# A change to a kernel

A Trainium2 kernel in raw Bass for eight cores. Each change is traced through the code before it is run; then its result is given, and at the end why.

## The inputs

From the reference program:

~~~python
kernel_name = 'mk_prb_d1_jaxref_4096_8fb84b'
def setup_inputs(seed: int = 0):
    np.random.seed(seed)
    _w = jnp.asarray
    def _L0_attn_setup():
        import jax, jax.numpy as jnp
        import numpy as np
        EMB = 4096
        HEADS = 32
        SCALE = 4
        D = EMB // HEADS
        HKV = HEADS // SCALE
        B, S = (2, 2048)
        key = jax.random.key(seed)
        ks = jax.random.split(key, 7)
        std = 0.02
        return {'x': jax.random.normal(ks[0], (B, S, EMB), jnp.float32), 'Wq': jax.random.normal(ks[1], (EMB, D, HEADS), jnp.float32) * std, 'bq': jnp.zeros((D, HEADS), jnp.float32), 'Wk': jax.random.normal(ks[2], (EMB, D, HKV), jnp.float32) * std, 'bk': jnp.zeros((D, HKV), jnp.float32), 'Wv': jax.random.normal(ks[3], (EMB, D, HKV), jnp.float32) * std, 'bv': jnp.zeros((D, HKV), jnp.float32)}
    _L0_attn_in = _L0_attn_setup()
    def _L0_ffn_setup():
        import jax, jax.numpy as jnp
        import numpy as np
        SCALING = 32.0 / 16.0
        def _dequantize(qweight, scales, zeros):
            high = (qweight >> 4).astype(jnp.float32)
            low = (qweight & 15).astype(jnp.float32)
            O, half = qweight.shape
            w = jnp.stack([high, low], axis=-1).reshape(O, half * 2)
            return w * scales.astype(jnp.float32)[:, None] + zeros.astype(jnp.float32)[:, None]
        key = jax.random.key(seed)
        ks = jax.random.split(key, 6)
        B, S, IN, OUT, R = (4, 2048, 4096, 4096, 16)
        x = jax.random.normal(ks[0], (B, S, IN), dtype=jnp.float32)
        qweight = jax.random.randint(ks[1], (OUT, IN // 2), 0, 256, dtype=jnp.int32)
        scales = (jax.random.uniform(ks[2], (OUT,), dtype=jnp.float32) * 0.01 + 0.0001).astype(jnp.float16)
        zeros = (jax.random.normal(ks[3], (OUT,), dtype=jnp.float32) * 0.05).astype(jnp.float16)
        lora_A = jax.random.normal(ks[4], (R, IN), dtype=jnp.float32) * (1.0 / np.sqrt(IN))
        lora_B = jax.random.normal(ks[5], (OUT, R), dtype=jnp.float32) * 0.01
        return {'x': x, 'qweight': qweight, 'scales': scales, 'zeros': zeros, 'lora_A': lora_A, 'lora_B': lora_B}
    _L0_ffn_in = _L0_ffn_setup()
    _d = {
        "L0_attn_x": _L0_attn_in["x"],
        "L0_attn_Wq": _L0_attn_in["Wq"],
        "L0_attn_bq": _L0_attn_in["bq"],
        "L0_attn_Wk": _L0_attn_in["Wk"],
        "L0_attn_bk": _L0_attn_in["bk"],
        "L0_attn_Wv": _L0_attn_in["Wv"],
        "L0_attn_bv": _L0_attn_in["bv"],
        "L0_ffn_qweight": _L0_ffn_in["qweight"],
        "L0_ffn_scales": _L0_ffn_in["scales"],
        "L0_ffn_zeros": _L0_ffn_in["zeros"],
        "L0_ffn_lora_A": _L0_ffn_in["lora_A"],
        "L0_ffn_lora_B": _L0_ffn_in["lora_B"],
    }
    _x0 = _d["L0_attn_x"]
    _d["L0_attn_x"] = jax.random.normal(jax.random.fold_in(jax.random.key(seed), 1), (1, 16384, 4096), dtype=_x0.dtype)
    del _x0
    return _d
~~~

## The kernel

This version passes the check below. Parts that the changes do not touch are left out, as marked.

~~~python
import numpy as np
import ml_dtypes
from contextlib import ExitStack
import concourse.bass as bass
import concourse.mybir as mybir
import concourse.bass_utils as _bu
from concourse.bass_utils import run_bass_kernel_spmd
if not getattr(_bu, "_ldw_patched", False):
    _orig_run_command = _bu.run_command
    def _run_command_ldw(cmd, *a, **kw):
        try:
            cmd = ["--enable-ldw-opt=true" if c == "--enable-ldw-opt=false" else c
# ... lines 13 to 21 left out
FP8 = mybir.dt.float8e4
I32 = mybir.dt.int32
U8 = mybir.dt.uint8
# ... lines 25 to 29 left out
TOKC = 2048
MT = TOKC // 128
KT = 32
# ... lines 33 to 38 left out
XS = 512.0
DENSE = (NU - MT) * KT
# ... lines 41 to 46 left out
def hit(s, off, period, n):
    q, r = divmod(s - off, period)
# ... lines 49 to 116 left out
LAST_AT = {OUT_AT[MT - 1, i // 2] + 3 + 5 * (i % 2): u for i, u in enumerate(LAST)}
# ... lines 118 to 140 left out
def build_program():
    nc = bass.Bass("TRN2", target_bir_lowering=False)
    xin = nc.dram_tensor("xin", [TOKC, 4096], F32, kind="ExternalInput").ap()
    wq = nc.dram_tensor("wq", [8192, 2048], F32, kind="ExternalInput").ap()
    wk = nc.dram_tensor("wk", [256, 16384], F32, kind="ExternalInput").ap()
    wv = nc.dram_tensor("wv", [256, 16384], F32, kind="ExternalInput").ap()
    qt = nc.dram_tensor("qt", [8192, 1024], I32, kind="ExternalInput").ap()
    aaug = nc.dram_tensor("aaug", [128, 544], F32, kind="ExternalInput").ap()
# ... lines 149 to 160 left out
    wqs_d = nc.dram_tensor("wqs_d", [256, 16384], BF16, kind="Internal").ap()
# ... lines 162 to 164 left out
    bd = nc.dram_tensor("bd", [1, 2048], BF16, kind="Internal").ap()
    od = nc.dram_tensor("od", [TOKC, 1152], F32, kind="Internal").ap()
    ogd = nc.dram_tensor("ogd", [TOKC, 1024], BF16, kind="Internal").ap()
    with ExitStack() as ctx:
        psum = lambda *a: ctx.enter_context(nc.psum_tensor(*a))
        XB = 16512
        TB = XB + 131072
        def sb(name, shape, dtype, off):
# ... lines 173 to 180 stand in the diff
        l1p = sb("l1p", [128, 128], F32, TB + 79872)
        sums = sb("sums", [128, 17], F32, TB + 81248)
        abf = sb("abf", [128, KT, 17], BF16, TB + 16384)
        tl = sb("tl", [128, 2, 512], F32, TB + 18432)
        xrl = sb("xrl", [128, 4, 512], F32, TB + 24576)
        xt0 = sb("xt0", [128, 4096], F32, TB + 32768)
        xt1 = sb("xt1", [128, 4096], F32, TB + 49152)
        xns = sb("xns", [128, 4096], BF16, TB + 65536)
        scl = sb("scl", [128, 512], F16, TB + 73728)
        bzl = sb("bzl", [128, 512], BF16, TB + 74752)
# ... lines 191 to 198 stand in the diff
        kbd = sb("kbd", [128, 4, 128], BF16, TB + 8704)
        qbd = sb("qbd", [128, 4, 128], BF16, TB + 9728)
        sel = sb("sel", [128, 4, 128], BF16, TB + 10752)
        et = sb("et", [128, 2048], BF16, TB + 11776)
# ... lines 203 to 205 left out
        ffw = sb("ffw", [128, 3, 4, 2048], U8, TB + 24576)
        raw = sb("raw", [128, 2, 1024], U8, TB + 49152)
# ... lines 208 to 211 left out
        fy = [sb(f"fy{i}", [128, 512], F32, TB + off) for i, off in
              enumerate((71680, 73728, 51200, 53248))]
        fz = [sb(f"fz{i}", [128, 512], F32, TB + off) for i, off in
              enumerate((0, 2048, 4096, 6144, 11776, 13824, 15872))]
# ... lines 216 to 222 left out
        stats = sb("stats", [128, 8, 6], F32, TB + 80992)
# ... lines 224 to 226 left out
        ogl = sb("ogl", [128, 2, 128], BF16, TB + 81248)
        pd = [psum("pd0", [128, 512], F32), psum("pd1", [128, 512], F32),
              psum("pd2", [128, 512], F32)]
        pa = psum("pa", [128, 512], F32)
# ... lines 231 to 237 stand in the diff
            return sems[-1]
        s_cst = sem("cst")
        s_br = sem("br")
# ... lines 241 to 247 stand in the diff
        s_yl = [sem(f"yl{i}") for i in range(4)]
        s_st = sem("st")
        s_sq = sem("sq")
        s_eps = sem("eps")
        s_rs = sem("rs")
        s_xn = sem("xn")
        s_tp = sem("tp")
        s_tv = sem("tv")
        s_ta = sem("ta")
        s_wl = [sem(f"wl{i}") for i in range(6)]
        s_wr = sem("wr")
# ... lines 259 to 265 stand in the diff
        s_wst = [sem("wst0"), sem("wst1")]
        s_abf = sem("abf")
        s_ones = sem("ones")
        s_lz = sem("lz")
        s_l1 = sem("l1")
        s_lp = sem("lp")
        s_ls = sem("ls")
        s_l1e = sem("l1e")
        s_rl = [sem(f"rl{i}") for i in range(8)]
        s_raw = [sem("raw0"), sem("raw1")]
        s_dq = sem("dq")
# ... lines 277 to 279 left out
        s_main = sem("main")
        s_t1 = sem("t1")
        s_l2 = sem("l2")
        s_t2 = sem("t2")
        s_xr = [sem("xr0"), sem("xr1"), sem("xr2")]
        s_add = sem("add")
# ... lines 286 to 311 left out
        for i, s_ in enumerate(sems):
            [nc.sync, nc.scalar, nc.vector, nc.tensor, nc.gpsimd][i % 5].sem_clear(s_)
        nc.all_engine_barrier()
        def oct_free(e, o):
            blk_i, part = divmod(o, 4)
            if part < 3:
                e.wait_ge(s_wr, 3 * blk_i + part + 1)
# ... lines 319 to 326 stand in the diff
            if u < MT:
                e.wait_ge(s_yl[u % 4], 16 * (u // 4 + 1))
            else:
                e.wait_ge(s_y[u % 3], 16 * nth(u, 3))
# ... lines 331 to 333 left out
        def sp_prog(e):
# ... lines 335 to 348 left out
                    wq_load(i + 2)
                if i % 2 == 1:
                    wq_store(i // 2)
            def y_store(u):
# ... lines 353 to 376 stand in the diff
            e.wait_ge(s_wl[3], 16)
# ... lines 378 to 383 stand in the diff
            e.wait_ge(s_wst[1], 16 * 16)
# ... lines 385 to 392 stand in the diff
                    e.wait_ge(s_B, 8 * (b - 1))
                for dst, src in ((kst, kd), (qst, qd)):
                    rows = src[b * 64:(b + 1) * 64, :].rearrange(
                        "(s t) (g d) -> (t g) s d", s=4, g=8)
# ... lines 397 to 405 left out
            def x_load(u):
# ... lines 407 to 409 left out
                e.dma_start(out=xr[:, u % 3, :],
                            in_=xin[m * 128:(m + 1) * 128, nb * 512:(nb + 1) * 512]
# ... lines 412 to 415 left out
            for s in range(-LEAD, DENSE + TAIL):
# ... lines 417 to 419 left out
                if nb is not None and nb >= 2:
                    if nb >= 3:
                        e.wait_ge(s_t1, 16 * (nb - 1))
                    e.dma_start(out=sc[:, nb % 2, :],
                                in_=scin[:, nb * 512:(nb + 1) * 512].to_broadcast([128, 512])
# ... lines 425 to 472 left out
        def pe_prog(e):
            def turn(m):
                for q in range(4):
                    e.wait_ge(s_xn, 2 * m + 1 + q // 2)
                    if m >= 1:
                        e.wait_ge(s_tv if q < 2 else s_ta, 2 * (m - 1) + q % 2 + 1)
                    for t in range(8):
                        k = 8 * q + t
                        ins = e.transpose(pt[q][:, t * 128:(t + 1) * 128],
                                          xns[:, k * 128:(k + 1) * 128], ident)
                    ins.then_inc(s_tp, 1)
            def bank0(u):
                b = (u + 2) % 3
                return ps[:, b * 512:(b + 1) * 512]
            def bank_free(n):
                if n < 3:
                    e.wait_ge(s_t2, MT - 2 + n)
                elif n == 3:
                    e.wait_ge(s_l1e, MT)
                else:
                    p = n - 4
                    if p < 32:
                        e.wait_ge(s_kq, p + 1)
                    elif p < 64:
                        e.wait_ge(s_ve, p - 31)
                    else:
                        e.wait_ge(s_kq, p - 31)
# ... lines 500 to 502 left out
            def low_rank_0(u):
                e.wait_ge(s_t1, u + 1)
                e.wait_ge(s_l1e, u + 1)
                if u == 0:
# ... lines 507 to 551 stand in the diff
                        oo = 4 * blk_i + o
                        if mg == 0:
                            oct_ready(oo)
                        for mm in range(4):
                            m = 4 * mg + mm
                            n = 16 * blk_i + m
                            if o == 0:
                                bank_free(n)
                            for kk in range(8):
                                k = 8 * o + kk
                                ins = e.matmul(ps[:, mm * 512:(mm + 1) * 512],
                                               xnT[:, k, m * 128:(m + 1) * 128],
                                               ring[:, (oo + 4) % 6 * 8 + kk, :],
                                               start=(k == 0), stop=(k == KT - 1))
                            if o == 3:
                                ins.then_inc(s_dm, 1)
                            if n == 1 and o == 0:
                                low_rank_0(MT - 1)
                        if mg == 3 and o < 3:
                            ins.then_inc(s_wr, 1)
            def dense_heads(blk_i):
                for tg in range(4):
                    for o in range(4):
                        oo = 4 * blk_i + o
                        if tg == 0:
                            oct_ready(oo)
                        for ct in range(4):
                            if o == 0:
                                bank_free(16 * blk_i + 4 * tg + ct)
                            for kk in range(8):
                                k = 8 * o + kk
                                ins = e.matmul(ps[:, ct * 512:(ct + 1) * 512],
                                               ring[:, (oo + 4) % 6 * 8 + kk,
                                                    ct * 128:(ct + 1) * 128],
                                               xnT[:, k, tg * 512:(tg + 1) * 512],
                                               start=(k == 0), stop=(k == KT - 1))
                            if o == 3:
                                ins.then_inc(s_dm, 1)
                        if tg == 3 and o < 3:
                            ins.then_inc(s_wr, 1)
# ... lines 592 to 597 left out
            def dense(s):
# ... lines 599 to 606 left out
                if c == 0 and q == 0:
                    if u >= MT + 3:
                        e.wait_ge(s_t2, u - 2)
                    else:
                        e.wait_ge(s_tv, 2 * MT)
                        e.wait_ge(s_ta, 2 * MT)
                if m == 0 and q == 0:
                    e.wait_ge(s_dq, 8 * nb + c + 1)
                k = 2 * c + q % 2 + 16 * (q // 2)
                hb = 2 * nb - 1 + c // 4
                ins = e.matmul(pd[u % 3][:, :], xnT[:, k, m * 128:(m + 1) * 128],
                               ffw[:, hb % 3, c % 4, q * 512:(q + 1) * 512].bitcast(FP8),
                               start=(c == 0 and q == 0), stop=(c == 7 and q == 3),
                               skip_group_check=True)
                if c == 7 and q == 3:
                    ins.then_inc(s_main, 1)
                elif m == 15 and q == 3 and c < 4:
                    ins.then_inc(s_fr, 1)
            def low_rank(u):
# ... lines 626 to 629 left out
                e.matmul(pd[u % 3][:, :], l1b[0:17, m * 128:(m + 1) * 128], bz[:, nb % 2, :],
                         start=True, stop=True, skip_group_check=True).then_inc(s_l2, 1)
            def scores(H):
# ... lines 633 to 636 left out
                else:
                    e.wait_ge(s_kq, 64)
                for j in (2 * hh, 2 * hh + 1):
                    ins = e.matmul(ps[:, j * 512:(j + 1) * 512],
                                   qst[32 * j:32 * j + 32, (g // 4) % 2, g % 4, :],
                                   kbd[32 * j:32 * j + 32].rearrange("p i e -> p (i e)"),
                                   start=True, stop=True, skip_group_check=True)
                ins.then_inc(s_A, 1)
            def turn_max(H):
                hh = H % 2
                e.wait_ge(s_mx, H + 1)
                e.matmul(ps[:, hh * 1024:hh * 1024 + 128], mx[:, hh, :], ident,
                         start=True, stop=True, skip_group_check=True).then_inc(s_mt, 1)
            def scores_t(H):
# ... lines 651 to 653 left out
                for j in (2 * hh, 2 * hh + 1):
                    e.matmul(ps[:, j * 512:(j + 1) * 512],
                             kst[32 * j:32 * j + 32, (g // 4) % 2, g % 4, :],
                             qbd[32 * j:32 * j + 32].rearrange("p i e -> p (i e)"),
                             start=True, stop=False, skip_group_check=True)
                if H == 0:
                    e.wait_ge(s_sel, 16)
                for i in range(4):
                    for j in (2 * hh, 2 * hh + 1):
                        ins = e.matmul(ps[:, j * 512 + i * 128:j * 512 + (i + 1) * 128],
                                       sel[32 * j:32 * j + 32, i, :], mts[32 * j:32 * j + 32, :],
                                       start=False, stop=True, skip_group_check=True)
                ins.then_inc(s_B, 1)
            def values(H):
                g, hh = divmod(H, 2)
                m = g // 8
                e.wait_ge(s_ex, H + 1)
                if H % 16 == 0:
                    e.wait_ge(s_v[m % 2], 32 * (m // 2 + 1))
                if hh == 0:
                    if g == 0:
                        e.wait_ge(s_zero, 2)
                        e.wait_ge(s_ones, 1)
                    else:
                        e.wait_ge(s_ev, g)
                for j in (2 * hh, 2 * hh + 1):
                    for i in range(4):
                        t = 4 * j + i
                        ins = e.matmul(pa[32 * i:32 * i + 9, j * 128:(j + 1) * 128],
                                       vt[:, m % 2, :, (g % 8) * 16 + t],
                                       et[:, t * 128:(t + 1) * 128],
                                       start=True, stop=True, skip_group_check=True)
                ins.then_inc(s_av, 1)
# ... lines 687 to 693 stand in the diff
                    if 1 <= k <= NH:
                        scores_t(k - 1)
                H = hit(s, S0 + AT_MT, HP, NH)
                if H is not None:
# ... lines 698 to 702 left out
        def dve_prog(e):
            def tile_stats(m, parts=None):
                if m >= 1:
                    e.wait_ge(s_st, 3 * m)
                for j in range(8):
# ... lines 708 to 715 stand in the diff
                e.wait_ge(s_st, 3 * m + 2)
                if m >= 1:
                    e.wait_ge(s_xn, 2 * m)
                e.wait_ge(s_sq, m + 1)
                e.reciprocal(rstd[:, 0:1], std).then_inc(s_st, 1)
                e.wait_ge(s_st, 3 * m + 3)
                e.tensor_scalar(rstd[:, 1:2], mv[:, 0:1], rstd[:, 0:1], -1.0, ALU.mult,
                                ALU.mult).then_inc(s_rs, 1)
            def tile_evict(m):
                for q in range(2):
                    e.wait_ge(s_tp, 4 * m + q + 1)
                    e.tensor_copy(xnT[:, 8 * q:8 * q + 8, m * 128:(m + 1) * 128],
                                  pt[q].rearrange("p (k t) -> p k t", k=8)).then_inc(s_tv, 1)
# ... lines 729 to 739 stand in the diff
                e.tensor_tensor(wraw[:, i % 2, 0:1024], wraw[:, i % 2, 0:1024],
                                wraw[:, i % 2, 1024:2048], ALU.add).then_inc(s_ws1, 1)
            def wq_sum2(i):
                q = i // 2
                e.wait_ge(s_ws1, i + 1)
                if i % 2 == 0 and q >= 2:
                    e.wait_ge(s_wst[q % 2], 16 * (q // 2))
                e.tensor_tensor(wsum[:, q % 2, i % 2, :], wraw[:, i % 2, 0:512],
# ... lines 748 to 754 stand in the diff
                                ALU.bitwise_and).then_inc(s_dq, 1)
            def split(n, half):
                nb, c = divmod(n, 8)
                hb = 2 * nb - 1 + c // 4
                src = raw[:, n % 2, :]
                if half == 1:
                    e.tensor_scalar(ffw[:, hb % 3, c % 4, 1024:2048], src, 15, None,
                                    ALU.bitwise_and).then_inc(s_dq, 1)
# ... lines 763 to 766 left out
                elif c < 4:
                    if nb >= 3:
                        e.wait_ge(s_main, 16 * (nb - 1))
# ... lines 770 to 773 left out
                e.tensor_scalar(ffw[:, hb % 3, c % 4, 0:1024], src, 4, None,
                                ALU.logical_shift_right)
            def parts_evict(m):
                e.wait_ge(s_l1, m + 1)
                if m >= 1:
                    e.wait_ge(s_ls, m)
                e.tensor_copy(l1p, ps[:, 1536:1664]).then_inc(s_lp, 1)
            def lora_evict(m):
                if m == 0:
                    e.wait_ge(s_cst, 80)
                    e.wait_ge(s_lz, 3)
                e.wait_ge(s_ls, m + 1)
                e.tensor_scalar(l1b[0:17, m * 128:(m + 1) * 128], ps[0:17, 1664:1792], lsc[:, 0:1],
                                None, ALU.mult).then_inc(s_l1e, 1)
            def scale_0(u):
                e.wait_ge(s_main, u + 1)
                if u == 0:
                    e.wait_ge(s_scl, 16)
                if u >= 2:
                    e.wait_ge(s_add, u - 1)
                b = (u + 2) % 3
                e.tensor_tensor(tl[:, u % 2, :], ps[:, b * 512:(b + 1) * 512], scl,
                                ALU.mult).then_inc(s_t1, 1)
            def add_low_0(u):
                e.wait_ge(s_l2, u + 1)
                e.wait_ge(s_t1, u + 1)
# ... lines 800 to 837 stand in the diff
            e.wait_ge(s_zero, 2)
            i = 0
            for mg in range(8):
                for _ in range(3 if mg else 0):
# ... lines 842 to 863 left out
            def row_max(H):
# ... lines 865 to 867 left out
                e.reduce_max(dst, ps[:, hh * 1024:(hh + 1) * 1024].rearrange(
                    "p (j i e) -> p j i e", j=2, i=4), axis=AX.X).then_inc(s_mx, 1)
            def max_rows(H):
# ... lines 871 to 875 left out
                mt = ps[p0:p0 + 64, hh * 1024:hh * 1024 + 128]
                e.tensor_copy(mts[p0:p0 + 64, :], mt).then_inc(s_r, 1)
            def scale(u):
                nb, m = divmod(u, MT)
                e.wait_ge(s_main, u + 1)
# ... lines 881 to 884 left out
                e.tensor_tensor(tt[:, u % 2, :], pd[u % 3][:, :], sc[:, nb % 2, :],
                                ALU.mult).then_inc(s_t1, 1)
            def add_low(u):
                e.wait_ge(s_l2, u + 1)
                e.wait_ge(s_t1, u + 1)
                e.tensor_tensor(tt[:, u % 2, :], pd[u % 3][:, :], tt[:, u % 2, :],
                                ALU.add).then_inc(s_t2, 1)
# ... lines 892 to 894 left out
            def attn_out(m, i):
# ... lines 896 to 903 left out
                e.tensor_tensor(og.rearrange("p (d h) -> p d h", h=8)[:, d, :],
                                ods[:, 0:8, d].rearrange("p h d -> p d h"),
                                ods[:, 8, d].unsqueeze(2).broadcast_to([128, 32, 8]),
                                ALU.mult).then_inc(s_og, 1)
            for s in range(DENSE + TAIL):
                H = hit(s, S0 + 1, HP, NH)
                if H is not None:
                    row_max(H)
                H = hit(s, S0 + AT_MT + 1, HP, NH)
# ... lines 913 to 925 left out
        def act_prog(e):
# ... lines 927 to 930 left out
            e.dma_start(out=sums, in_=sumin).then_inc(s_cst, 16)
            e.dma_start(out=bks, in_=bkin.rearrange("o (p c) -> p (o c)", p=128)
                        ).then_inc(s_br, 16)
            e.dma_start(out=bqs, in_=bqin.rearrange("o (j p c) -> p (o j) c", j=4, p=128)
                        ).then_inc(s_br, 16)
# ... lines 936 to 942 stand in the diff
                e.wait_ge(s_st, 3 * m + 2)
                e.activation(std, mv[:, 1:2], AF.Sqrt, bias=epsc,
                             scale=1.0 / (XS * XS)).then_inc(s_sq, 1)
                e.wait_ge(s_rs, m + 1)
# ... lines 947 to 953 stand in the diff
                    e.wait_ge(s_tp, 4 * m + q + 1)
                    e.activation(xnT[:, 8 * q:8 * q + 8, m * 128:(m + 1) * 128],
                                 pt[q].rearrange("p (k t) -> p k t", k=8),
                                 AF.Identity).then_inc(s_ta, 1)
            def kq_store(n):
                blk_i, r = divmod(n, 16)
# ... lines 960 to 966 stand in the diff
            for n in range(32, 64):
                vb, r = divmod(n - 32, 16)
                tg, ct = divmod(r, 4)
# ... lines 970 to 980 stand in the diff
                hh = H % 2
                e.wait_ge(s_B, H + 1)
                if H >= 2:
                    e.wait_ge(s_av, H - 1)
                e.activation(et[:, hh * 1024:(hh + 1) * 1024],
                             ps[:, hh * 1024:(hh + 1) * 1024], AF.Exp,
                             scale=INVSQ / (XS * XS)).then_inc(s_ex, 1)
# ... lines 988 to 999 left out
            for s in range(DENSE + TAIL):
                H = hit(s, S0 + HP + 1, HP, NH)
# ... lines 1002 to 1009 left out
            for i, u in enumerate(LAST):
                stored(e, u)
                e.dma_start(out=fz[i], in_=out_rows(u)).then_inc(s_zl[i], 16)
            for i, u in enumerate(LAST):
                e.wait_ge(s_zx, i + 1)
                e.dma_start(out=out_rows(u), in_=fz[i]).then_inc(s_zs, 16)
            e.wait_ge(s_zs, 16 * len(LAST))
        def pool_prog(e):
            e.memset(epsc, EPS / (XS * XS)).then_inc(s_eps, 1)
# ... lines 1019 to 1025 stand in the diff
                if o < 16:
                    src, nb = (wk, blk_i) if blk_i < 2 else (wv, blk_i - 2)
                else:
                    src, nb = wqs_d, blk_i - 4
                    for i in range(2):
                        e.wait_ge(s_wst[i], 16 * (8 * nb + 2 * part + 2))
                e.dma_start(out=ring[:, a * 8:(a + 1) * 8, :].rearrange("p k n -> p (k n)"),
                            in_=src[nb * 128:(nb + 1) * 128, part * 4096:(part + 1) * 4096]
                            ).then_inc(s_wl[o % 6], 16)
# ... lines 1035 to 1063 stand in the diff
                    e.wait_ge(s_xn, 2 * (MT - 1))
                    e.wait_ge(s_cp, MT - 1)
                    octet(0)
                    octet(1)
                if m == MT:
# ... lines 1069 to 1076 stand in the diff
            octet(4)
            for i in range(4):
                e.wait_ge(s_yl[i], 64)
            octet(5)
            for o in range(6, 24):
# ... lines 1082 to 1085 left out
            def raw_load(n):
                if n >= 2:
                    e.wait_ge(s_dq, n - 1)
                e.dma_start(out=raw[:, n % 2, :],
                            in_=qt[n * 128:(n + 1) * 128, :]).then_inc(s_raw[n % 2], 16)
# ... lines 1091 to 1105 left out
            def diagonal(g, dst, src, prior, prior_n):
# ... lines 1107 to 1110 left out
                e.tensor_tensor(dst, src[:, b % 2, g % 4, :].unsqueeze(1).broadcast_to([128, 4, 128]),
                                mask[:, 0:4].unsqueeze(2).broadcast_to([128, 4, 128]),
                                ALU.mult).then_inc(s_kb, 1)
            def add_x(u):
                nb, m = divmod(u, MT)
                e.wait_ge(s_xr[u % 3], 16 * nth(u, 3))
                if direct(u):
# ... lines 1118 to 1125 left out
                    e.tensor_tensor(y, y, a.unsqueeze(2).broadcast_to([128, 128, 4]),
                                    ALU.add).then_inc(s_add, 1)
                    e.wait_ge(s_add, ADDS[u] - 1)
                e.wait_ge(s_t2, u + 1)
                e.tensor_tensor(xr[:, u % 3, :], xr[:, u % 3, :], tt[:, u % 2, :],
                                ALU.add).then_inc(s_add, 1)
            def add_og(u):
# ... lines 1133 to 1137 left out
                e.tensor_tensor(y, y, og[:, nb * 128:(nb + 1) * 128].unsqueeze(2).broadcast_to(
                    [128, 128, 4]), ALU.add).then_inc(s_fx, 1)
            def add_last(u):
# ... lines 1141 to 1145 left out
                e.tensor_tensor(y, y, og[:, nb * 128:(nb + 1) * 128].unsqueeze(2).broadcast_to(
                    [128, 128, 4]), ALU.add).then_inc(s_zx, 1)
# ... lines 1148 to 1172 left out
def _host_layouts(Wq, bq, Wk, bk, Wv, bv, qweight, lora_A, lora_B):
# ... lines 1174 to 1191 left out
    return dict(wq=np.ascontiguousarray(wq_t), wk=np.ascontiguousarray(wk_t),
                wv=np.ascontiguousarray(wv_t), bqin=np.ascontiguousarray(bq_p),
                bkin=np.ascontiguousarray(bk_p), bvin=np.ascontiguousarray(bv_p),
                qt=np.ascontiguousarray(qt_t), aaug=np.ascontiguousarray(aaug_t),
                lorabt=np.ascontiguousarray(lora_B.T))
def _constants():
# ... lines 1198 to 1203 left out
    lsc = np.full((17, 1), 2.0 / XS, dtype=np.float32)
    lsc[16] = 1.0 / XS
    sums = (p[:, None] % 32 == np.arange(17)[None, :]).astype(np.float32)
    return dict(sumin=sums, identin=np.eye(128, dtype=BF), maskin=mask.astype(BF),
                selin=sel.reshape(128, 512).astype(BF), lscin=lsc)
def kernel(L0_attn_x, L0_attn_Wq, L0_attn_bq, L0_attn_Wk, L0_attn_bk, L0_attn_Wv,
# ... lines 1210 to 1221 left out
    for core in range(NCORES):
        m = dict(shared)
        m["xin"] = np.ascontiguousarray(x2[core * TOKC:(core + 1) * TOKC])
# ... lines 1225 to 1229 left out
~~~

## The check

Each version is built for the chip and then run in the instruction-level simulator with its race detector on. The run must end, and the outputs must be finite and agree with the reference within bounds. A version can fail by a data race, a semaphore race, a deadlock, NaN or inf, wrong values, a read of memory that it has not written, or a refusal by the build. The simulator fills memory that was never written with NaN and refuses most reads of bytes that still belong to an earlier tile. The race detector takes semaphore waits and drains, with what follows from them, as order. Queue order serves between TensorE's matmuls and transposes, except in the row-tile case below; on another engine it does not order a compute instruction's write after an earlier compute instruction's read, whatever the distance. It also counts as data races, when nothing orders them, two engines on one PSUM bank and 32-partition quadrant, reads included; two matmuls from different row tiles of one tiling mode into one bank and quadrant; and two Pool instructions in which different Q7 cores both read or both write the same 16 partitions, the cores being counted from each operand's start partition. A wait on an engine's compute instruction covers its earlier compute instructions. Most reads of SBUF or PSUM bytes last written under another tensor's name are refused, padding included.

## Change 1, to the kernel above

~~~diff
--- before.py
+++ after.py
@@ -173,8 +173,9 @@
             return nc.alloc_sbuf_tensor_at(name, shape, dtype, offset=off).ap()
         xnT = sb("xnT", [128, KT, TOKC], BF16, XB)
         ffw0 = sb("ffw0", [128, 2, 4, 2048], U8, TB)
-        rawl = [sb(f"rawl{i}", [128, 1024], U8, TB + off) for i, off in
-                enumerate([17472 + 1024 * i for i in range(6)] + [28672, 29696])]
+        rawl = sb("rawl", [128, KT, 4096], U8, XB)[:, 16:24, 2048:3072]
+        xts = sb("xts", [128, KT, 1024], F32, XB)
+        xt2, xt3 = xts[:, 0:8, 512:1024], xts[:, 8:16, 512:1024]
         bqs = sb("bqs", [128, 4, 8], F32, TB + 80640)
         bks = sb("bks", [128, 8], F32, TB + 80768)
         bsum = sb("bsum", [128, 2, 8], BF16, TB + 80800)
@@ -191,8 +192,8 @@
         ring = sb("ring", [128, 48, 512], BF16, TB)
         wraw = sb("wraw", [128, 2, 2048], F32, TB + 49152)
         wsum = sb("wsum", [128, 2, 2, 512], BF16, TB + 65536)
-        bias = sb("bias", [128, 4, 512], BF16, TB + 69632)
-        stg = sb("stg", [128, 2, 512], BF16, TB + 73728)
+        bias = sb("bias", [128, 2, 512], BF16, TB + 69632)
+        stg = sb("stg", [128, 4, 512], BF16, TB + 71680)
         kst = sb("kst", [128, 2, 4, 128], BF16, TB)
         qst = sb("qst", [128, 2, 4, 128], BF16, TB + 2048)
         vt = sb("vt", [128, 2, 9, 128], BF16, TB + 4096)
@@ -231,7 +232,13 @@
         ps = psum("ps", [128, 2048], F32)
         pt = [pd[0][:].bitcast(BF16), pd[1][:].bitcast(BF16), pd[2][:].bitcast(BF16),
               pa[:].bitcast(BF16)]
-        xt = [xt0, xt1]
+        xt01 = [xt0.rearrange("p (k n) -> p k n", k=8), xt1.rearrange("p (k n) -> p k n", k=8)]
+        def xt(m):
+            return (xt2, xt3)[m - 2] if m in (2, 3) else xt01[m % 2]
+        def x_sem(m):
+            return s_x[m] if m in (2, 3) else s_x[m % 2]
+        def x_cnt(m):
+            return 16 * (1 if m < 4 else m // 2)
         sems = []
         def sem(name):
             sems.append(ctx.enter_context(nc.semaphore("s_" + name)))
@@ -241,7 +248,7 @@
         s_bias = sem("bias")
         s_bst = sem("bst")
         s_bl = sem("bl")
-        s_x = [[sem(f"x{i}{j}") for j in range(4)] for i in range(2)]
+        s_x = [[sem(f"x{i}{j}") for j in range(4)] for i in range(4)]
         s_cp = sem("cp")
         s_scl = sem("scl")
         s_bzl = sem("bzl")
@@ -259,7 +266,7 @@
         s_dm = sem("dm")
         s_kq = sem("kq")
         s_ve = sem("ve")
-        s_sg = [sem("sg0"), sem("sg1")]
+        s_sg = [sem(f"sg{i}") for i in range(4)]
         s_wa = [sem("wa0"), sem("wa1")]
         s_ws1 = sem("ws1")
         s_ws = sem("ws")
@@ -319,8 +326,8 @@
             else:
                 e.wait_ge(s_dm, 16 * (blk_i + 1))
         def sg_free(e, n):
-            if n >= 2:
-                e.wait_ge(s_sg[n % 2], 16 * (n // 2))
+            if n >= 4:
+                e.wait_ge(s_sg[n % 4], 16 * (n // 4))
         def nth(u, n):
             return sum(1 for w in range(MT, u + 1) if w % n == u % n)
         def stored(e, u):
@@ -353,24 +360,28 @@
                 e.wait_ge(s_add, u + 1)
                 e.dma_start(out=out_rows(u), in_=xrl[:, u % 4, :]).then_inc(s_yl[u % 4], 16)
             for m in range(MT):
-                if m >= 2:
-                    e.wait_ge(s_xn, 2 * (m - 1))
-                    e.wait_ge(s_cp, m - 1)
+                if 3 <= m <= 5:
+                    e.wait_ge(s_rl[(1, 5, 7)[m - 3]], 16)
+                if m >= 4:
+                    p = m - 4 if m < 6 else m - 2
+                    e.wait_ge(s_xn, 2 * (p + 1))
+                    e.wait_ge(s_cp, p + 1)
                 for j in range(4):
-                    e.dma_start(out=xt[m % 2][:, j * 1024:(j + 1) * 1024],
-                                in_=xin[m * 128:(m + 1) * 128, j * 1024:(j + 1) * 1024]
-                                ).then_inc(s_x[m % 2][j], 16)
-                if m == 2:
+                    e.dma_start(out=xt(m)[:, 2 * j:2 * j + 2, :],
+                                in_=xin[m * 128:(m + 1) * 128, j * 1024:(j + 1) * 1024
+                                        ].rearrange("p (k n) -> p k n", k=2)
+                                ).then_inc(x_sem(m)[j], 16)
+                if m == 4:
                     e.dma_start(out=scl, in_=scin[:, 0:512].to_broadcast([128, 512])
                                 ).then_inc(s_scl, 16)
-                if m >= 4:
-                    y_store(m - 4)
-            y_store(12)
-            y_store(13)
+                if m >= 6:
+                    y_store(m - 6)
+            for u in range(10, 14):
+                y_store(u)
             e.wait_ge(s_tp, 4 * MT)
             e.wait_ge(s_bst, 16)
             e.dma_start(out=bias.rearrange("p a n -> p (a n)"),
-                        in_=bd.to_broadcast([128, 2048])).then_inc(s_bl, 16)
+                        in_=bd[:, 0:1024].to_broadcast([128, 1024])).then_inc(s_bl, 16)
             y_store(14)
             y_store(15)
             e.wait_ge(s_cp, MT)
@@ -378,6 +389,11 @@
             wq_load(0)
             wq_load(1)
             for i in range(64):
+                if i == 40:
+                    e.wait_ge(s_kq, 32)
+                    e.dma_start(out=bias.rearrange("p a n -> p (a n)"),
+                                in_=bd[:, 1024:2048].to_broadcast([128, 1024])
+                                ).then_inc(s_bl, 16)
                 wq_next(i)
             e.wait_ge(s_ws, 64)
             e.wait_ge(s_wst[0], 16 * 16)
@@ -385,8 +401,8 @@
             e.dma_start(out=sc[:, 1, :],
                         in_=scin[:, 512:1024].to_broadcast([128, 512])).then_inc(s_sc[1], 16)
             e.dma_start(out=xr[:, 1, :], in_=xin[0:128, 512:1024]).then_inc(s_xr[1], 16)
-            e.wait_ge(s_sg[0], 16 * 48)
-            e.wait_ge(s_sg[1], 16 * 48)
+            for i in range(4):
+                e.wait_ge(s_sg[i], 16 * 24)
             e.wait_ge(s_dm, 96)
             def kq_load(b):
                 if b >= 2:
@@ -507,45 +523,79 @@
                     e.wait_ge(s_bzl, 32)
                 e.matmul(bank0(u), l1b[:, u * 128:(u + 1) * 128], bzl,
                          start=True, stop=True, skip_group_check=True).then_inc(s_l2, 1)
-            for m in range(MT + 1):
+            def low_factors(u):
+                e.wait_ge(s_tv, 2 * (u + 1))
+                e.wait_ge(s_ta, 2 * (u + 1))
+                if u == 0:
+                    e.wait_ge(s_abf, 16)
+                    e.wait_ge(s_lz, 3)
+                else:
+                    e.wait_ge(s_l1e, u)
+                for k in range(KT):
+                    j = k % 4
+                    ins = e.matmul(ps[32 * j:32 * j + 17, 1536:1664], abf[:, k, :],
+                                   xnT[:, k, u * 128:(u + 1) * 128],
+                                   start=(k < 4), stop=(k >= KT - 4),
+                                   skip_group_check=True)
+                ins.then_inc(s_l1, 1)
+            def factor_sum(u):
+                e.wait_ge(s_lp, u + 1)
+                e.matmul(ps[0:17, 1664:1792], sums, l1p,
+                         start=True, stop=True, skip_group_check=True).then_inc(s_ls, 1)
+            def chunk_0(u, c):
+                if c == 0:
+                    e.wait_ge(s_tv, 2 * (u + 1))
+                    e.wait_ge(s_ta, 2 * (u + 1))
+                    if u >= 3:
+                        e.wait_ge(s_t2, u - 2)
+                if u == 0:
+                    e.wait_ge(s_dq, c + 1)
+                for q in range(4):
+                    k = 2 * c + q % 2 + 16 * (q // 2)
+                    ins = e.matmul(bank0(u), xnT[:, k, u * 128:(u + 1) * 128],
+                                   ffw0[:, c // 4, c % 4, q * 512:(q + 1) * 512].bitcast(FP8),
+                                   start=(c == 0 and q == 0), stop=(c == 7 and q == 3),
+                                   skip_group_check=True)
+                if c == 7:
+                    ins.then_inc(s_main, 1)
+            turn(0)
+            turn(1)
+            low_factors(0)
+            chunk_0(0, 0)
+            chunk_0(1, 0)
+            turn(2)
+            factor_sum(0)
+            chunk_0(0, 1)
+            chunk_0(1, 1)
+            low_factors(1)
+            chunk_0(2, 0)
+            chunk_0(2, 1)
+            factor_sum(1)
+            for c in range(2, 6):
+                for u in range(3):
+                    chunk_0(u, c)
+                if c == 2:
+                    low_factors(2)
+                if c == 3:
+                    factor_sum(2)
+            turn(3)
+            for u in range(3):
+                chunk_0(u, 6)
+                chunk_0(u, 7)
+                if u == 1:
+                    low_rank_0(0)
+            low_rank_0(1)
+            for m in range(4, MT + 1):
                 if m < MT:
                     turn(m)
-                if m >= 1:
-                    u = m - 1
-                    e.wait_ge(s_tv, 2 * m)
-                    e.wait_ge(s_ta, 2 * m)
-                    if u == 0:
-                        e.wait_ge(s_abf, 16)
-                        e.wait_ge(s_lz, 3)
-                    else:
-                        e.wait_ge(s_l1e, u)
-                    for k in range(KT):
-                        j = k % 4
-                        ins = e.matmul(ps[32 * j:32 * j + 17, 1536:1664], abf[:, k, :],
-                                       xnT[:, k, u * 128:(u + 1) * 128],
-                                       start=(k < 4), stop=(k >= KT - 4),
-                                       skip_group_check=True)
-                    ins.then_inc(s_l1, 1)
-                    if u >= 3:
-                        e.wait_ge(s_t2, u - 2)
-                    for c in range(8):
-                        if u == 0:
-                            e.wait_ge(s_dq, c + 1)
-                        if c == 3:
-                            e.wait_ge(s_lp, u + 1)
-                            e.matmul(ps[0:17, 1664:1792], sums, l1p,
-                                     start=True, stop=True,
-                                     skip_group_check=True).then_inc(s_ls, 1)
-                        if c == 4 and u >= 1:
-                            low_rank_0(u - 1)
-                        for q in range(4):
-                            k = 2 * c + q % 2 + 16 * (q // 2)
-                            ins = e.matmul(bank0(u), xnT[:, k, u * 128:(u + 1) * 128],
-                                           ffw0[:, c // 4, c % 4,
-                                                q * 512:(q + 1) * 512].bitcast(FP8),
-                                           start=(c == 0 and q == 0), stop=(c == 7 and q == 3),
-                                           skip_group_check=True)
-                    ins.then_inc(s_main, 1)
+                u = m - 1
+                low_factors(u)
+                for c in range(8):
+                    if c == 3:
+                        factor_sum(u)
+                    if c == 4:
+                        low_rank_0(u - 1)
+                    chunk_0(u, c)
             def dense_tokens(blk_i):
                 for mg in range(4):
                     for o in range(4):
@@ -687,7 +737,8 @@
             for s in range(DENSE + TAIL):
                 k = hit(s, S0, HP, NH + 2)
                 if k is not None:
-                    if k >= 2:
+                    if k >= 3 and k % 2 == 1:
+                        values(k - 3)
                         values(k - 2)
                     if k < NH:
                         scores(k)
@@ -708,8 +759,8 @@
                     if j == 4 and parts is not None:
                         parts_evict(parts)
                     if j % 2 == 0:
-                        e.wait_ge(s_x[m % 2][j // 2], 16 * (m // 2 + 1))
-                    ins = e.bn_stats(out=stats[:, j, :], in_=xt[m % 2][:, j * 512:(j + 1) * 512])
+                        e.wait_ge(x_sem(m)[j // 2], x_cnt(m))
+                    ins = e.bn_stats(out=stats[:, j, :], in_=xt(m)[:, j, :])
                 ins.then_inc(s_st, 1)
                 e.wait_ge(s_st, 3 * m + 1)
                 e.bn_aggr(out=mv, in_=stats).then_inc(s_st, 1)
@@ -729,11 +780,11 @@
             def kq_evict(n):
                 blk_i = n // 16
                 e.wait_ge(s_dm, n + 1)
-                if n == 0:
-                    e.wait_ge(s_bl, 16)
+                if n == 0 or n == 64:
+                    e.wait_ge(s_bl, 16 if n == 0 else 32)
                 sg_free(e, n)
-                e.tensor_tensor(stg[:, n % 2, :], ps[:, (n % 4) * 512:(n % 4 + 1) * 512],
-                                bias[:, blk_i if blk_i < 2 else blk_i - 2, :],
+                e.tensor_tensor(stg[:, n % 4, :], ps[:, (n % 4) * 512:(n % 4 + 1) * 512],
+                                bias[:, blk_i % 2, :],
                                 ALU.add).then_inc(s_kq, 1)
             def wq_sum1(i):
                 e.wait_ge(s_wa[i % 2], 16 * (i // 2 + 1))
@@ -748,7 +799,7 @@
                                 wraw[:, i % 2, 512:1024], ALU.add).then_inc(s_ws, 1)
             def split_0(n):
                 e.wait_ge(s_rl[n], 16)
-                src = rawl[n]
+                src = rawl[:, n, :]
                 e.tensor_scalar(ffw0[:, n // 4, n % 4, 0:1024], src, 4, None,
                                 ALU.logical_shift_right)
                 e.tensor_scalar(ffw0[:, n // 4, n % 4, 1024:2048], src, 15, None,
@@ -800,38 +851,58 @@
                 b = (u + 2) % 3
                 e.tensor_tensor(tl[:, u % 2, :], ps[:, b * 512:(b + 1) * 512], tl[:, u % 2, :],
                                 ALU.add).then_inc(s_t2, 1)
+            def bias_sums():
+                e.wait_ge(s_br, 32)
+                e.tensor_scalar(bsum[:, 0, :], bks, XS, None, ALU.mult).then_inc(s_bias, 1)
+                e.tensor_tensor(bqs[:, 0:2, :], bqs[:, 0:2, :], bqs[:, 2:4, :],
+                                ALU.add).then_inc(s_bias, 1)
+                e.wait_ge(s_bias, 2)
+                e.tensor_tensor(bqs[:, 0, :], bqs[:, 0, :], bqs[:, 1, :],
+                                ALU.add).then_inc(s_bias, 1)
+                e.wait_ge(s_bias, 3)
+                e.tensor_scalar(bsum[:, 1, :], bqs[:, 0, :], XS, None,
+                                ALU.mult).then_inc(s_bias, 1)
             e.memset(ps[:, 1536:1664], 0.0).then_inc(s_lz, 1)
             tile_stats(0)
-            e.wait_ge(s_br, 32)
-            e.tensor_scalar(bsum[:, 0, :], bks, XS, None, ALU.mult).then_inc(s_bias, 1)
-            e.tensor_tensor(bqs[:, 0:2, :], bqs[:, 0:2, :], bqs[:, 2:4, :],
-                            ALU.add).then_inc(s_bias, 1)
-            e.wait_ge(s_bias, 2)
-            e.tensor_tensor(bqs[:, 0, :], bqs[:, 0, :], bqs[:, 1, :],
-                            ALU.add).then_inc(s_bias, 1)
-            e.wait_ge(s_bias, 3)
-            e.tensor_scalar(bsum[:, 1, :], bqs[:, 0, :], XS, None,
-                            ALU.mult).then_inc(s_bias, 1)
             tile_stats(1)
             tile_evict(0)
-            for n in range(5):
-                split_0(n)
+            split_0(0)
+            parts_evict(0)
+            tile_stats(2)
             tile_evict(1)
-            for n in range(5, 8):
-                split_0(n)
-            for m in range(1, MT + 2):
-                if 3 <= m <= MT:
+            split_0(1)
+            tile_evict(2)
+            lora_evict(0)
+            split_0(2)
+            parts_evict(1)
+            split_0(3)
+            lora_evict(1)
+            tile_stats(3)
+            split_0(4)
+            parts_evict(2)
+            split_0(5)
+            lora_evict(2)
+            split_0(6)
+            split_0(7)
+            tile_evict(3)
+            tile_stats(4)
+            scale_0(0)
+            scale_0(1)
+            add_low_0(0)
+            add_low_0(1)
+            for m in range(4, MT + 2):
+                if 5 <= m <= MT:
                     tile_evict(m - 1)
-                if m >= 2:
-                    scale_0(m - 2)
+                scale_0(m - 2)
                 if m + 1 < MT:
                     tile_stats(m + 1, m - 1)
                 elif m <= MT:
                     parts_evict(m - 1)
                 if m <= MT:
                     lora_evict(m - 1)
-                if m >= 2:
-                    add_low_0(m - 2)
+                add_low_0(m - 2)
+                if m == 6:
+                    bias_sums()
             e.memset(mx, 0.0).then_inc(s_zero, 1)
             e.wait_ge(s_ta, 2 * MT)
             e.memset(pa[:, :], 0.0).then_inc(s_zero, 1)
@@ -936,7 +1007,7 @@
             e.wait_ge(s_eps, 1)
             e.activation(lnc[:, 4:5], epsc, AF.Sqrt)
             for m in range(MT):
-                if m == 2:
+                if m == 9:
                     e.wait_ge(s_bias, 4)
                     e.dma_start(out=bd.rearrange("o (a p c) -> p (o a) c", a=2, p=128),
                                 in_=bsum).then_inc(s_bst, 16)
@@ -947,7 +1018,8 @@
                 if m >= 1:
                     e.wait_ge(s_tp, 4 * m)
                 for h in range(2):
-                    e.activation(xns[:, h * 2048:(h + 1) * 2048], xt[m % 2][:, h:4096:2],
+                    e.activation(xns[:, h * 2048:(h + 1) * 2048].rearrange(
+                        "p (k n) -> p k n", k=8), xt(m)[:, :, h:512:2],
                                  AF.Identity, bias=rstd[:, 1:2],
                                  scale=rstd[:, 0:1]).then_inc(s_xn, 1)
                 for q in range(2, 4):
@@ -960,7 +1032,7 @@
                 dst, nb = (kd, blk_i) if blk_i < 2 else (qd, blk_i - 4)
                 e.wait_ge(s_kq, n + 1 if blk_i < 2 else n - 31)
                 e.dma_start(out=dst[r * 128:(r + 1) * 128, nb * 512:(nb + 1) * 512],
-                            in_=stg[:, n % 2, :]).then_inc(s_sg[n % 2], 16)
+                            in_=stg[:, n % 4, :]).then_inc(s_sg[n % 4], 16)
             for n in range(32):
                 kq_store(n)
             e.wait_ge(s_cst, 80)
@@ -970,11 +1042,11 @@
                 h = 4 * vb + ct
                 e.wait_ge(s_dm, n + 1)
                 sg_free(e, n)
-                e.activation(stg[:, n % 2, :], ps[:, (n % 4) * 512:(n % 4 + 1) * 512],
+                e.activation(stg[:, n % 4, :], ps[:, (n % 4) * 512:(n % 4 + 1) * 512],
                              AF.Identity, bias=bvs[:, h:h + 1], scale=1.0 / XS).then_inc(s_ve, 1)
                 e.wait_ge(s_ve, n - 31)
                 e.dma_start(out=vd[(n - 32) * 128:(n - 31) * 128, :],
-                            in_=stg[:, n % 2, :]).then_inc(s_sg[n % 2], 16)
+                            in_=stg[:, n % 4, :]).then_inc(s_sg[n % 4], 16)
             for n in range(64, 96):
                 kq_store(n)
             def exps(H):
@@ -1019,7 +1091,7 @@
             e.memset(bzl, 0.0).then_inc(s_lz, 1)
             e.memset(l1b, 0.0).then_inc(s_lz, 1)
             def raw_load_0(n):
-                e.dma_start(out=rawl[n], in_=qt[n * 128:(n + 1) * 128, :]).then_inc(s_rl[n], 16)
+                e.dma_start(out=rawl[:, n, :], in_=qt[n * 128:(n + 1) * 128, :]).then_inc(s_rl[n], 16)
             def octet(o):
                 a = (o + 4) % 6
                 blk_i, part = divmod(o, 4)
@@ -1035,29 +1107,31 @@
             def oct_landed(o):
                 e.wait_ge(s_wl[o % 6], 16 * (o // 6 + 1))
             def keep_x(m):
-                e.wait_ge(s_x[m % 2][0], 16 * (m // 2 + 1))
+                e.wait_ge(x_sem(m)[0], x_cnt(m))
                 if m >= 4:
                     stored(e, m - 4)
-                e.tensor_copy(xrl[:, m % 4, :], xt[m % 2][:, 0:512]).then_inc(s_cp, 1)
+                e.tensor_copy(xrl[:, m % 4, :], xt(m)[:, 0, :]).then_inc(s_cp, 1)
             def add_x_0(u):
                 e.wait_ge(s_t2, u + 1)
                 e.wait_ge(s_cp, u + 1)
                 e.tensor_tensor(xrl[:, u % 4, :], xrl[:, u % 4, :], tl[:, u % 2, :],
                                 ALU.add).then_inc(s_add, 1)
             keep_x(0)
-            e.wait_ge(s_x[0][3], 16)
-            for n in range(2):
+            e.dma_start(out=abf.rearrange("p k r -> p (k r)"), in_=aaug).then_inc(s_abf, 16)
+            keep_x(1)
+            e.wait_ge(s_x[2][2], 16)
+            for n in range(8):
                 raw_load_0(n)
-            e.dma_start(out=abf.rearrange("p k r -> p (k r)"), in_=aaug).then_inc(s_abf, 16)
-            e.wait_ge(s_x[1][1], 16)
-            for n in range(2, 8):
-                raw_load_0(n)
-            keep_x(1)
+            keep_x(2)
             e.wait_ge(s_lz, 3)
             e.dma_start(out=bzl[0:16, :], in_=lorabt[:, 0:512]).then_inc(s_bzl, 16)
             e.dma_start(out=bzl[16:17, :], in_=zrin[:, 0:512]).then_inc(s_bzl, 16)
-            e.wait_ge(s_dq, 8)
-            for m in range(1, MT + 2):
+            keep_x(3)
+            add_x_0(0)
+            add_x_0(1)
+            for m in range(4, MT + 2):
+                if m == 4:
+                    keep_x(4)
                 if m + 1 < MT:
                     keep_x(m + 1)
                 if m == MT - 2:
@@ -1069,8 +1143,7 @@
                     e.wait_ge(s_main, MT)
                     octet(2)
                     octet(3)
-                if m >= 2:
-                    add_x_0(m - 2)
+                add_x_0(m - 2)
             e.wait_ge(s_l1, MT)
             e.wait_ge(s_add, MT)
             oct_landed(3)
~~~

### Trace

1. The hunks in diff order.
- `rawl` becomes a U8 view inside the `xnT` bytes (k 16..23, row bytes 2048..3071). `xt2` and `xt3` are F32 views there (k 0..7 and 8..15, row bytes 2048..4095).
- `bias` shrinks to two blocks. `stg` grows to four slots at TB+71680.
- `xt(m)`, `x_sem(m)` and `x_cnt(m)` select the x buffer, semaphore and count. `s_x` gets four rows, `s_sg` four entries, and `sg_free` has period 4.
- SP: x loads wait on `s_rl` for m = 3..5 and on `s_xn`/`s_cp` from m = 4. `y_store` moves from `m - 4` to `m - 6`. `bias` is loaded in two halves.
- PE: the first three tiles are interleaved by chunk. `values` runs in pairs.
- DVE: stats, evict and split are reordered, and `bias_sums` moves to m = 6.
- ACT: the `bst` store moves to m = 9, with 3-D views and four `stg` slots.
- Pool: raw loads, `keep_x` and `add_x_0` are reordered, and the `s_dq` 8 wait is gone.

2. Do the views in `xnT` collide with live data? One k row is 2048 bf16 = 4096 bytes, so byte 2048 is token 1024, tile 8. The first `xnT` write there is the eviction of tile 8. ACT writes k 16..31 behind `s_tp` from `turn(8)`. PE passed `s_dq` 8 in `chunk_0(0, 7)` before that, so all `split_0` reads are finished. DVE writes k 0..15 behind ACT's `s_xn` (through `s_tp`) and its own `s_st` waits. Pool's copies of tiles 2 and 3 are covered because the x load of tile 6 waits `s_cp` 5 and DVE waits on that load. Every k of tile 8 onward is rewritten as `xnT` before PE reads it. No data clash follows.

3. Shapes and counts of the x path. `xt(m)[:, 2j:2j+2, :]` is [128, 2, 512] against a source rearranged to the same shape. ACT's `xt(m)[:, :, h:512:2]` is [128, 8, 256], matching the rearranged half of `xns`. `x_cnt` is 16 for m = 0..3, 32 for m = 4 and 5, 48 for m = 6, and 128 for m = 15 on the two shared rows. Loads into row 0 are m = 0, 4, 6, 8, ..., so those counts are right.

4. `bias` and `stg`. `bias` ends at 69632 + 2048 = 71680, and `stg` ends at 71680 + 4096 = 75776, as before. `bias[:, blk_i % 2, :]` takes blocks 0, 1, then 0, 1 again for n = 64..95. The second load waits `s_kq` 32, the last K eviction, and n = 64 waits `s_bl` 32. The 96 stores give 24 per `s_sg` entry, which matches `16 * 24`. At i = 40 SP has issued weight loads through 41, while the printed DVE loop does at most 3 x 7 = 21 sums among its first eight groups, so no cycle is seen there. Which later tensors reuse TB+71680 besides `fy` is partly in lines left out.

5. PE against DVE at the start. PE runs `turn(0)`, `turn(1)`, `low_factors(0)`, `chunk_0(0, 0)`. DVE's `tile_stats(1)` needs `s_sq` 2, hence ACT's eviction of tile 0, hence `turn(0)`, which comes first. `chunk_0(1, 0)` needs `s_tv` 4; DVE reaches `tile_evict(1)` after `split_0(0)`, `parts_evict(0)` (served by `low_factors(0)`) and `tile_stats(2)`. `lora_evict(0)` needs `s_ls` 1, sent after `turn(2)`. `low_factors(1)` then gets `s_l1e` 1. `parts_evict(2)` needs `s_l1` 3 after the c = 2 chunks, for which `s_dq` 3 is already sent. `turn(3)` feeds `tile_evict(3)`. `low_rank_0(0)` waits `s_t1` 1, met by `scale_0(0)` after `tile_stats(4)`. Tile 4 is loaded behind `s_xn` 2, `s_cp` 1 and `s_rl[5]`, all of which arrive. This interleave runs.

6. Its PSUM banks. `bank0` gives 2, 0, 1 for u = 0, 1, 2, so the three open groups sit in different banks. `chunk_0(3, 0)` reuses bank 2 behind `s_t2` 1. Bank 3 passes between PE and DVE through `s_l1`, `s_lp`, `s_ls` and `s_l1e`. Clean.

7. SP against Pool around tile 4: does the later `y_store` still come early enough? Pool's `keep_x(m)` has `if m >= 4: stored(e, m - 4)` before `e.tensor_copy(xrl[:, m % 4, :], xt(m)[:, 0, :]).then_inc(s_cp, 1)`. For m = 4, `stored(e, 0)` takes the printed branch `e.wait_ge(s_yl[u % 4], 16 * (u // 4 + 1))`, that is `s_yl[0]` at 16.
SP raises `s_yl[0]` in `y_store(0)`, which the loop calls as `y_store(m - 6)`, so at m = 6 and after the four loads of m = 6.

8. What does SP need to reach that point?
- m = 4: p = 0, `s_xn` 2, `s_cp` 1.
- m = 5: p = 1, `s_xn` 4, `s_cp` 2.
- m = 6: `p = m - 2` = 4, so `s_xn` 10 and `e.wait_ge(s_cp, p + 1)` = `s_cp` 5.

Pool's copies before m = 4 are `keep_x(0)` to `keep_x(3)`, so `s_cp` stands at 4. The fifth increment is `keep_x(4)`, first in the `m == 4` trip. It waits for `s_yl[0]` 16, which SP sends only after passing `s_cp` 5. Each waits for the other.

9. Can anything else break the cycle? `s_yl` is raised in `y_store` on SP, and the calls printed are those in this loop and those after it, all behind the m = 6 waits. `add_x_0(0)` runs before `keep_x(4)`, so `s_add` 1 is already there; the sum is ready and only its store is never issued. In the earlier order m = 4 needed `s_cp` 3 and then called `y_store(0)`, so `keep_x(4)` could follow; at m = 6 the need for `s_cp` 5 came after that. The change moved the store past a wait that depends on it. The wait is met on every schedule, since the xrl slots number four and the x slots that m = 6 reuses hold tile 4.

10. The rest, briefly. `bias_sums` at m = 6 precedes ACT's m = 9 wait and needs nothing from ACT there. `values(k - 3)` and `values(k - 2)` run on odd k from 3, covering H = 0 and 1 first and, if `NH` is even, all H by k = NH + 1; the lines defining `NH` are left out.

11. Weighing: the data paths and the PE/DVE interleave close on printed lines. The SP/Pool cycle between `s_cp` 5 and `s_yl[0]` 16 is certain and early. The forecast is a deadlock with SP held before the loads of tile 6 and Pool held in `keep_x(4)`.

Verdict before the run: it deadlocks (chance of passing: 3 in 100).

### Result

The version deadlocked.

~~~text
DeadlockException: Deadlock detected!
simulate(): machine quiescent with 5 timeline(s) still parked — deadlock:
  Core 0: SP waits for PL, PL waits for SP.
  Core 0: SP is stuck at I-290 (EventSemaphore, just before kernel.py:370): s_cp (Sem121) is 4 and must be >= 5. PL I-23726 (TensorCopy, kernel.py:1113) would add 1, but comes 1 instruction after I-23725, where PL is stuck; 11 more instructions would add to it.
  Core 0: PL is stuck at I-23725 (EventSemaphore, just before kernel.py:1113): s_yl0 (Sem124) is 0 and must be >= 16. SP I-296 (DMACopy, kernel.py:361) would add 16, but comes 6 instructions after I-290, where SP is stuck; 3 more instructions would add to it.
  Core 0: DVE is stuck at I-18121 (EventSemaphore, just before kernel.py:763): s_x00 (Sem105) is 32 and must be >= 48. SP I-291 (DMACopy, kernel.py:370) would add 16, but comes 1 instruction after I-290, where SP is stuck; 4 more instructions would add to it.
  Core 0: PE is stuck at I-2419 (EventSemaphore, just before kernel.py:543): s_lp (Sem160) is 4 and must be >= 5. DVE I-18129 (TensorCopy, kernel.py:831) would add 1, but comes 8 instructions after I-18121, where DVE is stuck; 11 more instructions would add to it.
  Core 0: ACT is stuck at I-21480 (EventSemaphore, just before kernel.py:1015): s_st (Sem128) is 18 and must be >= 20. DVE I-18135 (BNStats, kernel.py:763) would add 1, but comes 14 instructions after I-18121, where DVE is stuck; 29 more instructions would add to it.
~~~

## Trying a fix

Steps 7 to 9 found this fault. The SP line (`s_cp` 4, needs 5) is the wait before the loads of tile 6; the PL line (`s_yl0` 0, needs 16) is `keep_x(4)`. The DVE, PE and ACT lines follow from the missing tile 6. `y_store(0)` must come before that `s_cp` wait.

~~~diff
--- before.py
+++ after.py
@@ -375,7 +375,7 @@
                     e.dma_start(out=scl, in_=scin[:, 0:512].to_broadcast([128, 512])
                                 ).then_inc(s_scl, 16)
-                if m >= 6:
-                    y_store(m - 6)
-            for u in range(10, 14):
+                if m >= 5:
+                    y_store(m - 5)
+            for u in range(11, 14):
                 y_store(u)
             e.wait_ge(s_tp, 4 * MT)
~~~

`y_store(0)` now follows the loads of tile 5. Its `s_add` 1 needs only tiles up to 4 and comes before `keep_x(4)`. Later, `y_store(m - 5)` needs `add_x_0(m - 5)`, which follows `keep_x(m - 2)`, and it precedes the `s_cp` wait that needs it. Stores still run 0 to 15 once each. The remaining risk is a race or a wrong value later in the kernel, where the new `stg` places or the paired `values` meet left-out lines. Chance of passing: 82 in 100.

The patched version passed the check.

The run confirms that issuing each store one trip earlier cures the cycle, and that the later parts of change 1 pass with it; the patched version was not run on a chip. It gives up one trip of the delay that the change gave the stores. The forecast's "which follows `keep_x(m - 2)`" is false at m = 6: `add_x_0(1)` comes before `keep_x(4)`, which does no harm. No other printed place needs the same repair.

## Why change 1 failed

A store that frees a slot must be issued before any wait, in its own queue, for a count that cannot arrive until the slot's next user has run. The rule comes from the code. In the kernel before change 1, `y_store(0)` came at m = 4, ahead of the loads of tile 6. The Trainium skill's page on debugging hangs lists unsatisfiable semaphore waits as a cause, so a chip would hang too (not run).

The trace in hindsight. Steps 7 to 9 decided the verdict, and they hold.

Step 3 is false where it says "128 for m = 15": `16 * (m // 2)` is 112, matching seven loads into that row (m = 1, 5, 7, 9, 11, 13, 15). The slip did not touch the verdict.

Step 5's start-up interleave is borne out: PE was parked with `s_lp` already 4, past the first three tiles. Steps 4 and 10 left reuse of TB+71680 and `NH` to lines left out; the patched version, which differs only in when the stores are issued, settles both for the simulator.

To carry over. When a change delays a store in one queue's loop by some trips, recompute for each trip which count the loop's next wait needs and whether the engine that sends that count first waits, directly or through another engine, for the delayed store.
